# A change to a kernel

A Trainium2 kernel in Tile for eight cores. Each change is traced through the code before it is run; then its result is given, and at the end why.

## The inputs

From the reference program:

~~~python
kernel_name = 'mk_flamingo_gated_d1_seqx_r4_8085e8'
~~~

The reference program's inputs, by name, type and shape, before any split over the cores:

~~~text
x: bfloat16 [32, 100, 512]
ctx_1024: bfloat16 [32, 361, 256]
g_xattn: bfloat16 [1]
g_ffn: bfloat16 [1]
L0_xattn_Wq: bfloat16 [512, 2048]
L0_xattn_Wk: bfloat16 [256, 2048]
L0_xattn_Wv: bfloat16 [256, 2048]
L0_xattn_Wo: bfloat16 [2048, 512]
L0_xattn_gq: bfloat16 [128]
L0_xattn_gk: bfloat16 [128]
L0_ffn_w_gate: bfloat16 [2048, 512]
L0_ffn_w_up: bfloat16 [2048, 512]
L0_ffn_w_down: bfloat16 [512, 2048]
~~~

## The kernel

This version passes the check below.

~~~python
import math
import concourse.bass as bass
import concourse.tile as tile
from concourse import mybir
from concourse.masks import make_identity
F32 = mybir.dt.float32
BF16 = mybir.dt.bfloat16
ACT = mybir.ActivationFunctionType
ALU = mybir.AluOpType
AX = mybir.AxisListType
ALL = ("core_a", "core_b", "hbm")
GROUPS = [list(range(8))]
MAGIC = 12582912.0
NB, S, SKV, DIM, CD, H, D, FF = 4, 100, 361, 512, 256, 16, 128, 2048
CH = [(0, 128), (128, 128), (256, 105)]
NBUF = {"k": 2, "s": 2, "a": 2, "m": 1, "w": 1}
def input_shard_spec():
    return {
        "x": (ALL, None, None),
        "ctx_1024": (ALL, None, None),
        "L0_ffn_w_gate": (ALL, None),
        "L0_ffn_w_up": (ALL, None),
        "L0_ffn_w_down": (None, ALL),
    }
def kernel(tc: tile.TileContext, ins: dict, outs: list) -> None:
    nc = tc.nc
    V, A, P, T, SY = nc.vector, nc.scalar, nc.gpsimd, nc.tensor, nc.sync
    x, ctx = ins["x"], ins["ctx_1024"]
    out = outs[0]
    with tc.sbuf_pool(name="pp", bufs=1) as pp, tc.psum_pool(name="psum", bufs=1) as ps:
        wpool = tc.sbuf_pool(name="wp", bufs=1)
        wp = wpool.__enter__()
        def bank(tag, shape, dt=F32):
            return ps.tile(shape, dt, tag=tag, name="ps_" + tag, bufs=NBUF[tag])
        A.preload_act_table_set("natural_log_exp_and_others")
        x_sb = pp.tile([S, NB, DIM], BF16, name="x_sb")
        wo = pp.tile([128, H, DIM], BF16, name="wo")
        gat = pp.tile([128, 8, 3072], BF16, name="gat")
        loc = wp.tile([128, 3072], BF16, name="loc")
        wq = pp.tile([128, 4, H * D], BF16, name="wq")
        wk = pp.tile([128, 2, H * D], BF16, name="wk")
        wv = pp.tile([128, 2, H * D], BF16, name="wv")
        ctxn = pp.tile([128, NB, 3, CD], BF16, name="ctxn")
        ctxTs = {}
        xnT = pp.tile([128, 4, NB, S], BF16, name="xnT")
        g2 = pp.tile([128, 2], BF16, name="g2")
        gs = pp.tile([128, 1], F32, name="gs")
        gg = pp.tile([128, 2], BF16, name="gg")
        tgx = pp.tile([128, 2], F32, name="tgx")
        ws = pp.tile([128, 3], F32, name="ws")
        cst = pp.tile([128, 4], F32, name="cst")
        wgn = wp.tile([128, 2, DIM], BF16, name="wgn")
        wun = wp.tile([128, 2, DIM], BF16, name="wun")
        wdn = wp.tile([128, 4, 256], BF16, name="wdn")
        rdens = pp.tile([S, 16, 4], F32, name="rdens")
        mcx = pp.tile([S, NB], F32, name="mcx")
        x1 = pp.tile([S, NB, DIM], F32, name="x1")
        identf = pp.tile([128, 128], F32, name="identf")
        identb = pp.tile([128, 128], BF16, name="identb")
        make_identity(nc, identf[:])
        V.tensor_copy(identb[:], identf[:])
        wqv = ins["L0_xattn_Wq"][:, :].rearrange("(c p) n -> p c n", p=128)
        wkv = ins["L0_xattn_Wk"][:, :].rearrange("(c p) n -> p c n", p=128)
        wvv = ins["L0_xattn_Wv"][:, :].rearrange("(c p) n -> p c n", p=128)
        def ld_ctx(b, e):
            e.dma_start(out=ctxn[:, b, 0:2, :], in_=ctx[b, 0:256, :].rearrange("(j p) c -> p j c", p=128))
            e.dma_start(out=ctxn[0:105, b, 2, :], in_=ctx[b, 256:361, :])
        def ld_w(t, v, g):
            SY.dma_start(out=t[:, :, g * 512:(g + 1) * 512], in_=v[:, :, g * 512:(g + 1) * 512])
        A.dma_start(out=x_sb[:, 0, :], in_=x[0, :, :])
        ld_ctx(0, SY)
        ld_w(wk, wkv, 0)
        ld_w(wq, wqv, 0)
        A.dma_start(out=wgn[:], in_=ins["L0_ffn_w_gate"][:, :].rearrange("(j p) c -> p j c", p=128))
        P.dma_start(out=g2[:, 0:1], in_=ins["L0_xattn_gq"][:].rearrange("(p o) -> p o", o=1))
        P.dma_start(out=g2[:, 1:2], in_=ins["L0_xattn_gk"][:].rearrange("(p o) -> p o", o=1))
        P.dma_start(out=gg[:, 0:1], in_=ins["g_xattn"][:].rearrange("(p o) -> p o", p=1).broadcast_to([128, 1]))
        P.dma_start(out=gg[:, 1:2], in_=ins["g_ffn"][:].rearrange("(p o) -> p o", p=1).broadcast_to([128, 1]))
        ld_w(wk, wkv, 1)
        ld_w(wq, wqv, 1)
        ld_w(wv, wvv, 0)
        A.dma_start(out=wun[:], in_=ins["L0_ffn_w_up"][:, :].rearrange("(j p) c -> p j c", p=128))
        A.dma_start(out=wdn[:], in_=ins["L0_ffn_w_down"][:, :].rearrange("(j p) c -> p j c", p=128))
        for g in range(2, 4):
            ld_w(wk, wkv, g)
            ld_w(wq, wqv, g)
            ld_w(wv, wvv, g - 1)
        ld_w(wv, wvv, 3)
        SY.dma_start(out=x_sb[:, 1:4, :], in_=x[1:4, :, :].rearrange("b s d -> s b d"))
        for b in range(1, NB):
            ld_ctx(b, SY)
        SY.dma_start(out=wo[:], in_=ins["L0_xattn_Wo"][:, :].rearrange("(h p) n -> p h n", p=128))
        onesb = pp.tile([128, 1], BF16, name="onesb")
        V.memset(onesb[:], 1.0)
        onesf = pp.tile([128, 128], F32, name="onesf")
        V.memset(onesf[:], 1.0 / (FF * DIM))
        magic = pp.tile([128, 1], F32, name="magic")
        V.memset(magic[:], MAGIC)
        kqs = []
        for i in range(6):
            t = pp.tile([128, 384], BF16, name=f"kq{i}")
            V.memset(t[:, SKV:384], 0.0)
            kqs.append(t)
        def rsqrt(dst, src, scale):
            A.activation(dst, src, ACT.Ln, scale=scale, bias=1e-5)
            A.activation(dst, dst, ACT.Exp, scale=-0.5)
        def ln1(b):
            st = pp.tile([S, 6], F32, name="st", bufs=2)
            mv = pp.tile([S, 2], F32, name="mv", bufs=2)
            rs = pp.tile([S, 1], F32, name="rs", bufs=2)
            V.bn_stats(st[:], x_sb[:, b, :])
            V.bn_aggr(mv[:], st[:])
            rsqrt(rs[:], mv[:, 1:2], 1.0)
            xn = pp.tile([S, DIM], BF16, name="xn", bufs=2)
            V.tensor_scalar(xn[:], x_sb[:, b, :], mv[:, 0:1], rs[:], op0=ALU.subtract, op1=ALU.mult)
            pt = bank("s", [128, 4, S], BF16)
            for c in range(4):
                T.transpose(pt[:, c, :], xn[:, c * 128:(c + 1) * 128], identb[:S, :S])
            A.activation(xnT[:, :, b, :], pt[:], ACT.Copy)
        def ctx_t(b):
            pt = bank("s", [128, 2, 384], BF16)
            for c in range(2):
                for (o, n) in CH:
                    T.transpose(pt[:, c, o:o + n], ctxn[:n, b, o // 128, c * 128:(c + 1) * 128], identb[:n, :n])
            ctxTs[b] = pp.tile([128, 2, 384], BF16, name="ctxT", bufs=2)
            V.tensor_copy(ctxTs[b][:, :, 0:SKV], pt[:, :, 0:SKV])
        def bcast(dst, col, n=S):
            T.matmul(dst, col.broadcast_to([n, 128]), identb[:n, :n], start=True, stop=True)
        part = pp.tile([128, 3], F32, name="part")
        parts = pp.tile([128, 8, 3], F32, name="parts")
        thr = pp.tile([128, 6], F32, name="thr")
        def wabs():
            for i, w in enumerate((wgn, wun, wdn)):
                jk = wp.tile([128, 1024], BF16, name="jk", bufs=1)
                A.activation(jk[:], w[:].rearrange("p a b -> p (a b)"), ACT.Abs, accum_out=part[:, i:i + 1])
            with tc.collective(replica_groups=GROUPS, shared_outs=[parts[:]], sems=1) as cc:
                (recv,) = cc.sems
                inc = cc.remote_dma_broadcast_einops(parts[:], part[:], remote_sem=recv, repeat="R p f -> S p R f")
                cc.wait_inc(recv, inc, acquire=[parts[:]])
        def wquant():
            tot = pp.tile([128, 3], F32, name="tot")
            V.tensor_reduce(tot[:], parts[:].rearrange("p r f -> p f r"), axis=AX.X, op=ALU.add)
            pm = bank("w", [128, 3])
            T.matmul(pm[:], onesf[:], tot[:], start=True, stop=True)
            V.tensor_scalar(ws[:], pm[:], 1e-5, None, op0=ALU.max)
            V.tensor_scalar(thr[:, 0:3], ws[:], 0.5, None, op0=ALU.mult)
            V.tensor_scalar(thr[:, 3:6], ws[:], -0.5, None, op0=ALU.mult)
            V.tensor_scalar(cst[:, 0:1], ws[:, 0:1], -1.0, None, op0=ALU.mult)
            V.tensor_tensor(cst[:, 1:2], ws[:, 0:1], ws[:, 1:2], op=ALU.mult)
            V.tensor_scalar(cst[:, 2:3], ws[:, 2:3], 1.0 / 127.0, None, op0=ALU.mult)
        wts = []
        def wquant_v(i):
            w = (wgn, wun, wdn)[i]
            n0, n1 = w.shape[1], w.shape[2]
            lo = wp.tile([128, n0, n1], BF16, name="lo", bufs=1)
            wt = wp.tile([128, n0, n1], BF16, name="wt", bufs=2)
            V.tensor_scalar(lo[:], w[:], thr[:, 3 + i:4 + i], None, op0=ALU.is_lt)
            V.scalar_tensor_tensor(wt[:], w[:], thr[:, i:i + 1], lo[:], op0=ALU.is_gt, op1=ALU.subtract)
            wts.append(wt)
        def wquant_t(i):
            wt = wts[i]
            for half in range(2):
                pt = bank("w", [128, 4, 128], BF16)
                for d in range(4):
                    if i < 2:
                        T.transpose(pt[:, d, :], wt[:, half, d * 128:(d + 1) * 128], identb[:])
                    else:
                        T.transpose(pt[:, d, :], wt[:, d, half * 128:(half + 1) * 128], identb[:])
                if i < 2:
                    dst = loc[:, i * 1024:(i + 1) * 1024].rearrange("p (d e) -> p d e", d=4)[:, :, half * 128:(half + 1) * 128]
                else:
                    dst = loc[:, 2048 + half * 512:2048 + (half + 1) * 512].rearrange("p (d e) -> p d e", d=4)
                V.tensor_copy(dst, pt[:])
        def wgather():
            with tc.collective(replica_groups=GROUPS, shared_outs=[gat[:]], sems=1) as cc:
                (recv,) = cc.sems
                inc = cc.remote_dma_broadcast_einops(gat[:], loc[:], remote_sem=recv, repeat="R p f -> S p R f")
                cc.wait_inc(recv, inc, acquire=[gat[:]])
        U = [{} for _ in range(16)]
        oTs = {}
        def q_mm(u):
            b, g = u // 4, u % 4
            pq = bank("a", [128, 4, S])
            for hl in range(4):
                h = g * 4 + hl
                for c in range(4):
                    T.matmul(pq[:, hl, :], wq[:, c, h * D:(h + 1) * D], xnT[:, c, b, :], start=c == 0, stop=c == 3)
            qb = pp.tile([128, 4, S], BF16, name="qb", bufs=3)
            A.activation(qb[:], pq[:], ACT.Copy)
            q2 = pp.tile([128, 4, S], BF16, name="q2", bufs=2)
            V.tensor_tensor(q2[:], qb[:], qb[:], op=ALU.mult)
            U[u]["qb"], U[u]["q2"] = qb, q2
        def norms(u):
            m = U[u]["m"]
            for hl in range(4):
                T.matmul(m[:S, 12 + hl:13 + hl], U[u]["q2"][:, hl, :], onesb[:], start=True, stop=True)
            rk = pp.tile([128, 12], F32, name="rk", bufs=3)
            rsqrt(rk[:], m[:, 0:12], 1.0 / D)
            rf = pp.tile([S, 4], F32, name="rf", bufs=2)
            rq = pp.tile([S, 4], BF16, name="rq", bufs=2)
            A.activation(rf[:], m[:S, 12:16], ACT.Ln, scale=1.0 / D, bias=1e-5)
            A.activation(rq[:], rf[:], ACT.Exp, scale=-0.5)
            U[u]["rk"], U[u]["rq"] = rk, rq
        def q_norm(u):
            qb, rq = U[u]["qb"], U[u]["rq"]
            pb = bank("a", [128, 4, S])
            for hl in range(4):
                bcast(pb[:, hl, :], rq[:, hl:hl + 1])
            qn = pp.tile([128, 4, S], BF16, name="qn", bufs=2)
            V.scalar_tensor_tensor(qn[:], qb[:], gs[:], pb[:], op0=ALU.mult, op1=ALU.mult)
            U[u]["qn"] = qn
        def k_mm(u, hl):
            b, g = u // 4, u % 4
            h = g * 4 + hl
            if hl == 0:
                U[u]["kts"], U[u]["kqs"] = [], []
                U[u]["m"] = bank("m", [128, 20])
            pk = bank("k", [128, SKV])
            for c in range(2):
                T.matmul(pk[:], wk[:, c, h * D:(h + 1) * D], ctxTs[b][:, c, 0:SKV], start=c == 0, stop=c == 1)
            kt = pp.tile([128, SKV], BF16, name="kt", bufs=13)
            V.tensor_copy(kt[:], pk[:])
            kq = kqs[(u * 4 + hl) % 6]
            if hl == 0:
                A.activation(kq[:, 0:SKV], pk[:], ACT.Square)
            else:
                e = P if hl == 2 else V
                e.tensor_tensor(kq[:, 0:SKV], kt[:], kt[:], op=ALU.mult)
            U[u]["kts"].append(kt)
            U[u]["kqs"].append(kq)
        def k_ss(u, hl):
            for j in range(3):
                T.matmul(U[u]["m"][:, hl * 3 + j:hl * 3 + j + 1], U[u]["kqs"][hl][:, j * 128:(j + 1) * 128], onesb[:], start=True, stop=True)
        def score(u, hl):
            kts, rk, qn = U[u]["kts"], U[u]["rk"], U[u]["qn"]
            if hl == 0:
                U[u]["pT"] = pp.tile([128, 3, 4, S], BF16, name="pT", bufs=2)
            pT = U[u]["pT"]
            sc = bank("s", [128, 3, S])
            for j, (o, n) in enumerate(CH):
                T.matmul(sc[:n, j, :], kts[hl][:, o:o + n], qn[:, hl, :], start=True, stop=True)
            for j, (o, n) in enumerate(CH):
                A.activation(pT[:n, j, hl, :], sc[:n, j, :], ACT.Exp, scale=rk[:n, hl * 3 + j:hl * 3 + j + 1])
        def den(u):
            pT = U[u]["pT"]
            sm = pp.tile([128, 4, S], BF16, name="sm", bufs=2)
            P.tensor_tensor(sm[:], pT[:, 0], pT[:, 1], op=ALU.add)
            P.tensor_tensor(sm[0:105], sm[0:105], pT[0:105, 2], op=ALU.add)
            U[u]["sm"] = sm
        def den_mm(u):
            sm = U[u]["sm"]
            m = U[u + 3]["m"] if u + 3 < 16 else bank("m", [128, 20])
            for hl in range(4):
                T.matmul(m[:S, 16 + hl:17 + hl], sm[:, hl, :], onesb[:], start=True, stop=True)
            V.reciprocal(rdens[:, u, :], m[:S, 16:20])
            rd = pp.tile([S, 4], BF16, name="rd", bufs=2)
            V.tensor_copy(rd[:], rdens[:, u, :])
            U[u]["rd"] = rd
        def pv(u, c):
            b, pT = u // 4, U[u]["pT"]
            if c == 0:
                U[u]["am"] = pp.tile([128, 2, 4, S], BF16, name="am", bufs=2)
            pa = bank("a", [128, 4, S])
            for j, (o, n) in enumerate(CH):
                T.matmul(pa[:], ctxn[:n, b, j, c * 128:(c + 1) * 128], pT[:n, j, :, :], start=j == 0, stop=j == 2)
            if c == 0:
                V.tensor_copy(U[u]["am"][:, c], pa[:])
            else:
                A.activation(U[u]["am"][:, c], pa[:], ACT.Copy)
        def den_b(u):
            pb = bank("a", [128, 4, S])
            for hl in range(4):
                bcast(pb[:, hl, :], U[u]["rd"][:, hl:hl + 1])
            rb = pp.tile([128, 4, S], BF16, name="rb", bufs=2)
            A.activation(rb[:], pb[:], ACT.Copy)
            U[u]["rb"] = rb
        def o_mm(u):
            b, g = u // 4, u % 4
            po = bank("a", [128, 4, S])
            for hl in range(4):
                h = g * 4 + hl
                for c in range(2):
                    T.matmul(po[:, hl, :], wv[:, c, h * D:(h + 1) * D], U[u]["am"][:, c, hl, :], start=c == 0, stop=c == 1)
            if g == 0:
                oTs[b] = pp.tile([128, H, S], BF16, name="oT", bufs=2)
            V.tensor_tensor(oTs[b][:, g * 4:g * 4 + 4, :], po[:], U[u]["rb"][:], op=ALU.mult)
        F = [{} for _ in range(NB)]
        def wo_mm(b, i):
            if i == 0:
                F[b]["pw"] = bank("w", [S, DIM])
            pw = F[b]["pw"]
            for h in range(4 * i, 4 * i + 4):
                T.matmul(pw[:], oTs[b][:, h, :], wo[:, h, :], start=h == 0, stop=h == H - 1)
        def ln2(b):
            pw = F[b]["pw"]
            V.scalar_tensor_tensor(x1[:, b, :], pw[:], tgx[:S, 0:1], x_sb[:, b, :], op0=ALU.mult, op1=ALU.add)
            st = pp.tile([S, 6], F32, name="st2", bufs=2)
            mv = pp.tile([S, 2], F32, name="mv2", bufs=2)
            rs = pp.tile([S, 1], F32, name="rs2", bufs=2)
            V.bn_stats(st[:], x1[:, b, :])
            V.bn_aggr(mv[:], st[:])
            rsqrt(rs[:], mv[:, 1:2], 1.0)
            y = fp.tile([S, DIM], F32, name="y", bufs=1)
            V.tensor_scalar(y[:], x1[:, b, :], mv[:, 0:1], rs[:], op0=ALU.subtract, op1=ALU.mult)
            mx = pp.tile([S, 1], F32, name="mx", bufs=2)
            V.tensor_reduce(mx[:], y[:], axis=AX.X, op=ALU.max, apply_absolute_value=True)
            V.tensor_scalar(mcx[:, b:b + 1], mx[:], 1e-5, None, op0=ALU.max)
            r = pp.tile([S, 1], F32, name="r", bufs=2)
            V.reciprocal(r[:], mcx[:, b:b + 1])
            V.tensor_scalar(r[:], r[:], 127.0, None, op0=ALU.mult)
            yf = y
            A.activation(yf[:], y[:], ACT.Identity, scale=r[:], bias=magic[:S])
            xq = fp.tile([S, DIM], BF16, name="xq", bufs=2)
            V.tensor_scalar(xq[:], yf[:], MAGIC + 127.0, MAGIC, op0=ALU.min, op1=ALU.subtract)
            V.tensor_scalar(xq[:], xq[:], mcx[:, b:b + 1], 1.0 / 127.0, op0=ALU.mult, op1=ALU.mult)
            F[b]["xq"] = xq
        def xq_t(b):
            xq = F[b]["xq"]
            px = bank("s", [128, 4, S], BF16)
            for c in range(4):
                T.transpose(px[:, c, :], xq[:, c * 128:(c + 1) * 128], identb[:S, :S])
            xqT = fp.tile([128, 4, S], BF16, name="xqT", bufs=2)
            A.activation(xqT[:], px[:], ACT.Copy)
            F[b]["xqT"] = xqT
            F[b]["ht"] = fp.tile([128, 16, S], F32, name="ht", bufs=2)
            F[b]["m4"] = fp.tile([128, 4, S], F32, name="m4", bufs=2)
        def gate_up(b, f0, tag):
            xqT, ht = F[b]["xqT"], F[b]["ht"]
            pg = bank(tag, [128, 2, 2, S])
            for w in range(2):
                for i in range(2):
                    for d in range(4):
                        o = w * 1024 + d * 256 + i * 128
                        T.matmul(pg[:, w, i, :], gat[:, f0 // 2, o:o + 128], xqT[:, d, :], start=d == 0, stop=d == 3)
            sg = fp.tile([128, 2, S], F32, name="sg", bufs=3)
            up = fp.tile([128, 2, S], F32, name="up", bufs=3)
            A.activation(sg[:], pg[:, 0], ACT.Exp, scale=cst[:, 0:1])
            A.activation(up[:], pg[:, 1], ACT.Copy)
            V.tensor_tensor(up[:], up[:], pg[:, 0], op=ALU.mult)
            A.activation(sg[:], sg[:], ACT.Ln, bias=1.0)
            A.activation(sg[:], sg[:], ACT.Exp, scale=-1.0)
            P.tensor_tensor(ht[:, f0:f0 + 2, :], sg[:], up[:], op=ALU.mult)
            if f0 % 4 == 2:
                V.tensor_reduce(F[b]["m4"][:, f0 // 4, :], ht[:, f0 - 2:f0 + 2, :].rearrange("p f t -> p t f"), axis=AX.X, op=ALU.max, apply_absolute_value=True)
        def quant(b):
            pt = bank("s", [S, 4, 128])
            for i in range(4):
                T.transpose(pt[:, i, :], F[b]["m4"][:, i, :], identf[:])
            mh = pp.tile([S, 1], F32, name="mh", bufs=2)
            V.tensor_reduce(mh[:], pt[:], axis=AX.XY, op=ALU.max)
            V.tensor_scalar(mh[:], mh[:], cst[:S, 1:2], 1e-5, op0=ALU.mult, op1=ALU.max)
            rr = pp.tile([S, 1], F32, name="rr", bufs=2)
            V.reciprocal(rr[:], mh[:])
            mb = fp.tile([S, 128], F32, name="mb", bufs=2)
            V.tensor_scalar(rr[:], rr[:], 127.0, cst[:S, 1:2], op0=ALU.mult, op1=ALU.mult)
            V.tensor_copy(mb[:], rr[:].broadcast_to([S, 128]))
            so = pp.tile([S, 1], F32, name="so", bufs=2)
            V.tensor_scalar(so[:], mh[:], cst[:S, 2:3], tgx[:S, 1:2], op0=ALU.mult, op1=ALU.mult)
            F[b]["so"] = so
            F[b]["mb"] = mb
        def quant_b(b):
            ht, mb = F[b]["ht"], F[b]["mb"]
            pb = bank("s", [128, S])
            T.matmul(pb[:], mb[:], identf[:S, :S], start=True, stop=True)
            rb = fp.tile([128, 1, S], F32, name="rbh", bufs=2)
            V.tensor_copy(rb[:, 0, :], pb[:])
            hq = fp.tile([128, 16, S], BF16, name="hq", bufs=1)
            for f in range(0, 16, 4):
                hs = fp.tile([128, 4, S], F32, name="hs", bufs=2)
                V.tensor_tensor(hs[:], ht[:, f:f + 4, :], rb[:].broadcast_to([128, 4, S]), op=ALU.mult)
                V.tensor_scalar(hq[:, f:f + 4, :], hs[:], MAGIC, MAGIC, op0=ALU.add, op1=ALU.subtract)
            F[b]["hq"] = hq
        def down(b, i):
            if i == 0:
                F[b]["po"] = bank("w", [S, DIM])
            po, hq = F[b]["po"], F[b]["hq"]
            for f in range(4 * i, 4 * i + 4):
                o = 2048 + (f % 2) * 512
                T.matmul(po[:], hq[:, f, :], gat[:, f // 2, o:o + 512], start=f == 0, stop=f == 15)
        def out_b(b):
            po, so = F[b]["po"], F[b]["so"]
            ob = fp.tile([S, DIM], BF16, name="ob", bufs=2)
            V.scalar_tensor_tensor(ob[:], po[:], so[:], x1[:, b, :], op0=ALU.mult, op1=ALU.add)
            F[b]["ob"] = ob
        def send(b):
            ob = F[b]["ob"]
            ev = fp.tile([S, 8, DIM], BF16, name="ev", bufs=1)
            with tc.collective(replica_groups=GROUPS, shared_outs=[ev[:]], sems=1) as cc:
                (recv,) = cc.sems
                inc = cc.remote_dma_broadcast_einops(ev[:], ob[:], remote_sem=recv, repeat="R p f -> S p R f")
                cc.wait_inc(recv, inc, acquire=[ev[:]])
            SY.dma_start(out=out[:, :, :].rearrange("(r b) s d -> b s r d", r=8)[b], in_=ev[:])
        ET = mybir.EngineType
        fp = None
        plan = {}
        def at(t, *fs):
            plan.setdefault(t, []).extend(fs)
        def open_fp():
            nonlocal fp
            wpool.__exit__(None, None, None)
            fpool = tc.sbuf_pool(name="fp", bufs=1, reuse_waits="tile")
            fp = fpool.__enter__()
            return fpool
        late = []
        for u in range(16):
            t = 4 * u
            at(t + 6, lambda u=u: den_mm(u))
            for hl in range(4):
                at(t + hl, lambda u=u, hl=hl: score(u, hl))
                if u >= 2:
                    at(t - 8 + hl, lambda u=u, hl=hl: k_mm(u, hl))
                    late.append((t - 6 + hl, lambda u=u, hl=hl: k_ss(u, hl)))
            if u >= 2:
                at(t - 6, lambda u=u: q_mm(u))
                late.append((t - 3, lambda u=u: norms(u)))
            if u >= 1:
                at(t - 1, lambda u=u: q_norm(u))
            at(t + 3, lambda u=u: den(u))
            at(t + 5, lambda u=u: pv(u, 0))
            at(t + 6, lambda u=u: pv(u, 1))
            at(t + 7, lambda u=u: den_b(u))
            at(t + 8, lambda u=u: o_mm(u))
        for t, f in late:
            at(t, f)
        for b in range(1, NB):
            at(16 * b - 12, lambda b=b: ln1(b))
            at(16 * b - 11, lambda b=b: ctx_t(b))
        at(3, wquant)
        for i in range(3):
            at(3 + 2 * i, lambda i=i: wquant_v(i))
            at(6 + 2 * i, lambda i=i: wquant_t(i))
        at(10, wgather)
        def plan_ffn(b, wo_t, ln_t, gate_t, tags, quant_t, down_t):
            for i in range(4):
                at(wo_t[i], lambda i=i: wo_mm(b, i))
            at(wo_t[3], lambda: ln2(b))
            at(ln_t, lambda: xq_t(b))
            for i in range(8):
                at(gate_t[i], lambda i=i: gate_up(b, 2 * i, tags[i % len(tags)]))
            at(quant_t, lambda: quant(b))
            at(quant_t + 1, lambda: quant_b(b))
            for i in range(4):
                at(down_t[i], lambda i=i: down(b, i))
            at(down_t[3], lambda: out_b(b))
            at(down_t[3] + 1, lambda: send(b))
        R = range
        for b in range(2):
            B0 = 16 * b + 21
            plan_ffn(b, R(B0, B0 + 4), B0 + 8, R(B0 + 9, B0 + 17), "kwkwkwkk", B0 + 18, R(B0 + 21, B0 + 25))
        plan_ffn(2, R(53, 57), 62, [65, 66, 67, 68, 70, 71, 72, 73], "ks", 76, [78, 79, 80, 81])
        plan_ffn(3, [61, 63, 66, 69], 74, R(75, 83), "ksa", 84, R(86, 90))
        with tc.manual_schedule(engines={ET.PE}):
            V.scalar_tensor_tensor(gs[:], g2[:, 0:1], 1.0 / math.sqrt(D), g2[:, 1:2], op0=ALU.mult, op1=ALU.mult)
            A.activation(tgx[:], gg[:], ACT.Exp, scale=2.0)
            V.tensor_scalar(tgx[:], tgx[:], 1.0, None, op0=ALU.add)
            V.reciprocal(tgx[:], tgx[:])
            V.tensor_scalar(tgx[:], tgx[:], -2.0, 1.0, op0=ALU.mult, op1=ALU.add)
            ln1(0)
            ctx_t(0)
            for u in range(2):
                for hl in range(4):
                    k_mm(u, hl)
                    if u == 1 and hl == 1:
                        norms(0)
                q_mm(u)
                for hl in range(4):
                    k_ss(u, hl)
                if u == 0:
                    wabs()
            q_norm(0)
            norms(1)
            fpool = None
            for t in range(max(plan) + 1):
                if t == 13:
                    fpool = open_fp()
                for f in plan.get(t, []):
                    f()
        fpool.__exit__(None, None, None)
~~~

## The check

Each version is built for the chip and then run in the instruction-level simulator with its race detector on. The run must end, and the outputs must be finite and agree with the reference within bounds. A version can fail by a data race, a semaphore race, a deadlock, NaN or inf, wrong values, a read of memory that it has not written, or a refusal by the build. The simulator fills memory that was never written with NaN and refuses most reads of bytes that still belong to an earlier tile. Tile gives a tile its slot at its first write; tiles of one tag take their slots in the order in which the code first writes them, while other ready work may be reordered; a deadlock over slots is found when the kernel is built.

## Change 1, to the kernel above

~~~diff
--- before.py
+++ after.py
@@ -57,8 +57,8 @@
         x1 = pp.tile([S, NB, DIM], F32, name="x1")
         identf = pp.tile([128, 128], F32, name="identf")
         identb = pp.tile([128, 128], BF16, name="identb")
-        make_identity(nc, identf[:])
-        V.tensor_copy(identb[:], identf[:])
+        make_identity(nc, identb[:])
+        V.tensor_copy(identf[:], identb[:])
         wqv = ins["L0_xattn_Wq"][:, :].rearrange("(c p) n -> p c n", p=128)
         wkv = ins["L0_xattn_Wk"][:, :].rearrange("(c p) n -> p c n", p=128)
         wvv = ins["L0_xattn_Wv"][:, :].rearrange("(c p) n -> p c n", p=128)
@@ -71,7 +71,6 @@
         ld_ctx(0, SY)
         ld_w(wk, wkv, 0)
         ld_w(wq, wqv, 0)
-        A.dma_start(out=wgn[:], in_=ins["L0_ffn_w_gate"][:, :].rearrange("(j p) c -> p j c", p=128))
         P.dma_start(out=g2[:, 0:1], in_=ins["L0_xattn_gq"][:].rearrange("(p o) -> p o", o=1))
         P.dma_start(out=g2[:, 1:2], in_=ins["L0_xattn_gk"][:].rearrange("(p o) -> p o", o=1))
         P.dma_start(out=gg[:, 0:1], in_=ins["g_xattn"][:].rearrange("(p o) -> p o", p=1).broadcast_to([128, 1]))
@@ -79,8 +78,9 @@
         ld_w(wk, wkv, 1)
         ld_w(wq, wqv, 1)
         ld_w(wv, wvv, 0)
-        A.dma_start(out=wun[:], in_=ins["L0_ffn_w_up"][:, :].rearrange("(j p) c -> p j c", p=128))
-        A.dma_start(out=wdn[:], in_=ins["L0_ffn_w_down"][:, :].rearrange("(j p) c -> p j c", p=128))
+        SY.dma_start(out=wgn[:], in_=ins["L0_ffn_w_gate"][:, :].rearrange("(j p) c -> p j c", p=128))
+        SY.dma_start(out=wun[:], in_=ins["L0_ffn_w_up"][:, :].rearrange("(j p) c -> p j c", p=128))
+        SY.dma_start(out=wdn[:], in_=ins["L0_ffn_w_down"][:, :].rearrange("(j p) c -> p j c", p=128))
         for g in range(2, 4):
             ld_w(wk, wkv, g)
             ld_w(wq, wqv, g)
@@ -101,6 +101,15 @@
             t = pp.tile([128, 384], BF16, name=f"kq{i}")
             V.memset(t[:, SKV:384], 0.0)
             kqs.append(t)
+        cur = [0]
+        def cp(dst, src, e):
+            if e == "x":
+                e = "v" if cur[0] in hot else "a"
+            if e == "a":
+                A.activation(dst, src, ACT.Copy)
+            else:
+                V.tensor_copy(dst, src)
+        hot = set()
         def rsqrt(dst, src, scale):
             A.activation(dst, src, ACT.Ln, scale=scale, bias=1e-5)
             A.activation(dst, dst, ACT.Exp, scale=-0.5)
@@ -186,7 +195,7 @@
                 for c in range(4):
                     T.matmul(pq[:, hl, :], wq[:, c, h * D:(h + 1) * D], xnT[:, c, b, :], start=c == 0, stop=c == 3)
             qb = pp.tile([128, 4, S], BF16, name="qb", bufs=3)
-            A.activation(qb[:], pq[:], ACT.Copy)
+            cp(qb[:], pq[:], "x")
             q2 = pp.tile([128, 4, S], BF16, name="q2", bufs=2)
             V.tensor_tensor(q2[:], qb[:], qb[:], op=ALU.mult)
             U[u]["qb"], U[u]["q2"] = qb, q2
@@ -221,7 +230,7 @@
             kt = pp.tile([128, SKV], BF16, name="kt", bufs=13)
             V.tensor_copy(kt[:], pk[:])
             kq = kqs[(u * 4 + hl) % 6]
-            if hl == 0:
+            if (hl == 0 or hl == 3) and cur[0] not in hot:
                 A.activation(kq[:, 0:SKV], pk[:], ACT.Square)
             else:
                 e = P if hl == 2 else V
@@ -263,10 +272,7 @@
             pa = bank("a", [128, 4, S])
             for j, (o, n) in enumerate(CH):
                 T.matmul(pa[:], ctxn[:n, b, j, c * 128:(c + 1) * 128], pT[:n, j, :, :], start=j == 0, stop=j == 2)
-            if c == 0:
-                V.tensor_copy(U[u]["am"][:, c], pa[:])
-            else:
-                A.activation(U[u]["am"][:, c], pa[:], ACT.Copy)
+            cp(U[u]["am"][:, c], pa[:], "x" if c == 0 else "a")
         def den_b(u):
             pb = bank("a", [128, 4, S])
             for hl in range(4):
@@ -300,14 +306,14 @@
             V.bn_stats(st[:], x1[:, b, :])
             V.bn_aggr(mv[:], st[:])
             rsqrt(rs[:], mv[:, 1:2], 1.0)
-            y = fp.tile([S, DIM], F32, name="y", bufs=1)
-            V.tensor_scalar(y[:], x1[:, b, :], mv[:, 0:1], rs[:], op0=ALU.subtract, op1=ALU.mult)
+            y = fp.tile([S, DIM], F32, name="y", bufs=2)
+            V.tensor_scalar(y[:], x1[:, b, :], mv[:, 0:1], None, op0=ALU.subtract)
             mx = pp.tile([S, 1], F32, name="mx", bufs=2)
             V.tensor_reduce(mx[:], y[:], axis=AX.X, op=ALU.max, apply_absolute_value=True)
-            V.tensor_scalar(mcx[:, b:b + 1], mx[:], 1e-5, None, op0=ALU.max)
+            V.tensor_scalar(mcx[:, b:b + 1], mx[:], rs[:], 1e-5, op0=ALU.mult, op1=ALU.max)
             r = pp.tile([S, 1], F32, name="r", bufs=2)
             V.reciprocal(r[:], mcx[:, b:b + 1])
-            V.tensor_scalar(r[:], r[:], 127.0, None, op0=ALU.mult)
+            V.tensor_scalar(r[:], r[:], 127.0, rs[:], op0=ALU.mult, op1=ALU.mult)
             yf = y
             A.activation(yf[:], y[:], ACT.Identity, scale=r[:], bias=magic[:S])
             xq = fp.tile([S, DIM], BF16, name="xq", bufs=2)
@@ -340,14 +346,21 @@
             A.activation(sg[:], sg[:], ACT.Ln, bias=1.0)
             A.activation(sg[:], sg[:], ACT.Exp, scale=-1.0)
             P.tensor_tensor(ht[:, f0:f0 + 2, :], sg[:], up[:], op=ALU.mult)
-            if f0 % 4 == 2:
-                V.tensor_reduce(F[b]["m4"][:, f0 // 4, :], ht[:, f0 - 2:f0 + 2, :].rearrange("p f t -> p t f"), axis=AX.X, op=ALU.max, apply_absolute_value=True)
+            m4 = F[b]["m4"]
+            if f0 in (2, 6, 10):
+                V.tensor_reduce(m4[:, f0 // 4, :], ht[:, f0 - 2:f0 + 2, :].rearrange("p f t -> p t f"), axis=AX.X, op=ALU.max, apply_absolute_value=True)
+            if f0 == 12:
+                V.tensor_reduce(m4[:, 3, :], ht[:, 12:14, :].rearrange("p f t -> p t f"), axis=AX.X, op=ALU.max, apply_absolute_value=True)
+                V.tensor_tensor(m4[:, 0:2, :], m4[:, 0:2, :], m4[:, 2:4, :], op=ALU.max)
+                V.tensor_tensor(m4[:, 0, :], m4[:, 0, :], m4[:, 1, :], op=ALU.max)
+            if f0 == 14:
+                V.tensor_reduce(m4[:, 3, :], ht[:, 14:16, :].rearrange("p f t -> p t f"), axis=AX.X, op=ALU.max, apply_absolute_value=True)
+                V.tensor_tensor(m4[:, 0, :], m4[:, 0, :], m4[:, 3, :], op=ALU.max)
         def quant(b):
-            pt = bank("s", [S, 4, 128])
-            for i in range(4):
-                T.transpose(pt[:, i, :], F[b]["m4"][:, i, :], identf[:])
+            pt = bank("s", [S, 128])
+            T.transpose(pt[:], F[b]["m4"][:, 0, :], identf[:])
             mh = pp.tile([S, 1], F32, name="mh", bufs=2)
-            V.tensor_reduce(mh[:], pt[:], axis=AX.XY, op=ALU.max)
+            V.tensor_reduce(mh[:], pt[:], axis=AX.X, op=ALU.max)
             V.tensor_scalar(mh[:], mh[:], cst[:S, 1:2], 1e-5, op0=ALU.mult, op1=ALU.max)
             rr = pp.tile([S, 1], F32, name="rr", bufs=2)
             V.reciprocal(rr[:], mh[:])
@@ -401,64 +414,63 @@
             fpool = tc.sbuf_pool(name="fp", bufs=1, reuse_waits="tile")
             fp = fpool.__enter__()
             return fpool
-        late = []
         for u in range(16):
             t = 4 * u
-            at(t + 6, lambda u=u: den_mm(u))
             for hl in range(4):
                 at(t + hl, lambda u=u, hl=hl: score(u, hl))
                 if u >= 2:
-                    at(t - 8 + hl, lambda u=u, hl=hl: k_mm(u, hl))
-                    late.append((t - 6 + hl, lambda u=u, hl=hl: k_ss(u, hl)))
+                    at(t - 8 + hl + 0.2, lambda u=u, hl=hl: k_mm(u, hl))
+                    at(t - 6 + hl + 0.7, lambda u=u, hl=hl: k_ss(u, hl))
             if u >= 2:
-                at(t - 6, lambda u=u: q_mm(u))
-                late.append((t - 3, lambda u=u: norms(u)))
+                at(t - 8 + 0.5, lambda u=u: q_mm(u))
+                at(t - 3 + 0.75, lambda u=u: norms(u))
             if u >= 1:
-                at(t - 1, lambda u=u: q_norm(u))
-            at(t + 3, lambda u=u: den(u))
-            at(t + 5, lambda u=u: pv(u, 0))
-            at(t + 6, lambda u=u: pv(u, 1))
-            at(t + 7, lambda u=u: den_b(u))
-            at(t + 8, lambda u=u: o_mm(u))
-        for t, f in late:
-            at(t, f)
+                at(t - 1 + 0.1, lambda u=u: q_norm(u))
+            at(t + 3.9, lambda u=u: den(u))
+            at(t + 5.5, lambda u=u: pv(u, 0))
+            at(t + 6.1, lambda u=u: pv(u, 1))
+            at(t + 6.6, lambda u=u: den_mm(u))
+            at(t + 8.1, lambda u=u: den_b(u))
+            at(t + 9.1, lambda u=u: o_mm(u))
         for b in range(1, NB):
             at(16 * b - 12, lambda b=b: ln1(b))
             at(16 * b - 11, lambda b=b: ctx_t(b))
         at(3, wquant)
         for i in range(3):
-            at(3 + 2 * i, lambda i=i: wquant_v(i))
-            at(6 + 2 * i, lambda i=i: wquant_t(i))
-        at(10, wgather)
-        def plan_ffn(b, wo_t, ln_t, gate_t, tags, quant_t, down_t):
+            at(3 + i, lambda i=i: wquant_v(i))
+            at(7 + 1.5 * i, lambda i=i: wquant_t(i))
+        at(10.8, wgather)
+        def plan_ffn(b, wo_t, ln_t, gate_t, tags, quant_t, qb_t, down_t):
             for i in range(4):
-                at(wo_t[i], lambda i=i: wo_mm(b, i))
-            at(wo_t[3], lambda: ln2(b))
-            at(ln_t, lambda: xq_t(b))
+                at(wo_t[i] + 0.3, lambda i=i: wo_mm(b, i))
+            at(wo_t[3] + 0.3, lambda: ln2(b))
+            at(ln_t + 0.3, lambda: xq_t(b))
             for i in range(8):
-                at(gate_t[i], lambda i=i: gate_up(b, 2 * i, tags[i % len(tags)]))
-            at(quant_t, lambda: quant(b))
-            at(quant_t + 1, lambda: quant_b(b))
+                at(gate_t[i] + 0.3, lambda i=i: gate_up(b, 2 * i, tags[i % len(tags)]))
+                hot.update((int(gate_t[i]), int(gate_t[i]) + 1))
+            at(quant_t + 0.3, lambda: quant(b))
+            at(qb_t + 0.3, lambda: quant_b(b))
             for i in range(4):
-                at(down_t[i], lambda i=i: down(b, i))
-            at(down_t[3], lambda: out_b(b))
-            at(down_t[3] + 1, lambda: send(b))
+                at(down_t[i] + 0.3, lambda i=i: down(b, i))
+            at(down_t[3] + 0.4, lambda: out_b(b))
+            at(down_t[3] + 1.4, lambda: send(b))
         R = range
         for b in range(2):
-            B0 = 16 * b + 21
-            plan_ffn(b, R(B0, B0 + 4), B0 + 8, R(B0 + 9, B0 + 17), "kwkwkwkk", B0 + 18, R(B0 + 21, B0 + 25))
-        plan_ffn(2, R(53, 57), 62, [65, 66, 67, 68, 70, 71, 72, 73], "ks", 76, [78, 79, 80, 81])
-        plan_ffn(3, [61, 63, 66, 69], 74, R(75, 83), "ksa", 84, R(86, 90))
+            B0 = 16 * b + 22
+            plan_ffn(b, R(B0, B0 + 4), B0 + 7, R(B0 + 8, B0 + 16), "kwkwkwkk", B0 + 18, B0 + 19, R(B0 + 21, B0 + 25))
+        plan_ffn(2, [53.5, 54, 54.5, 55], 60, [61, 61.5, 62, 63, 63.5, 64, 65, 66], "ks", 68, 69, [70, 70.5, 71, 71.5])
+        plan_ffn(3, [64, 65, 66, 69.5], 74, R(75, 83), "ksa", 84, 85, R(86, 90))
         with tc.manual_schedule(engines={ET.PE}):
             V.scalar_tensor_tensor(gs[:], g2[:, 0:1], 1.0 / math.sqrt(D), g2[:, 1:2], op0=ALU.mult, op1=ALU.mult)
             A.activation(tgx[:], gg[:], ACT.Exp, scale=2.0)
             V.tensor_scalar(tgx[:], tgx[:], 1.0, None, op0=ALU.add)
             V.reciprocal(tgx[:], tgx[:])
             V.tensor_scalar(tgx[:], tgx[:], -2.0, 1.0, op0=ALU.mult, op1=ALU.add)
-            ln1(0)
             ctx_t(0)
             for u in range(2):
                 for hl in range(4):
+                    if u == 0 and hl == 1:
+                        ln1(0)
                     k_mm(u, hl)
                     if u == 1 and hl == 1:
                         norms(0)
@@ -470,9 +482,10 @@
             q_norm(0)
             norms(1)
             fpool = None
-            for t in range(max(plan) + 1):
-                if t == 13:
+            for t in sorted(plan):
+                cur[0] = int(t)
+                if t >= 13 and fpool is None:
                     fpool = open_fp()
-                for f in plan.get(t, []):
+                for f in plan[t]:
                     f()
         fpool.__exit__(None, None, None)
~~~

### Trace

1. Hunks in order.
- Identity: `make_identity` fills `identb`; `identf` becomes the copy.
- DMA: `wgn`, `wun`, `wdn` move from `A` to `SY`, `wgn` also later in the list.
- New `cur`, `hot`, `cp`: Python choice of engine for copies.
- `q_mm`: `qb` copy goes through `cp`. `k_mm`: hl 3 also squares on `A` outside `hot`; hl 0 leaves `A` inside it. `pv`: copy of c 0 through `cp`.
- `ln2`: `y` bufs 1 to 2, holds x minus mean; `rs` moves into `mcx` and `r`.
- `gate_up`, `quant`: `m4` folded to row 0; one transpose into [S, 128].
- Plan: fractional times, `late` gone, `wquant_v` at 3, 4, 5, `wquant_t` at 7, 8.5, 10, FFN times moved.
- Preamble: `ctx_t(0)` and `k_mm(0,0)` before `ln1(0)`; loop over `sorted(plan)`.

2. Identity. Zero and one are exact in bf16, so `V.tensor_copy(identf[:], identb[:])` gives an exact F32 identity. Every transpose follows both writes in the code, and Tile tracks them. The inside of `make_identity` is not printed; a bf16 target is an ordinary SBUF operand.

3. DMA. The three tiles are still written whole, before `wabs` reads them. The loads have equal source and destination dtype and no transpose, so they suit the HWDGE queue of SY. Readers wait for completion through Tile, not through queue order.

4. `cp` and `hot`. Are the names bound before use? `hot = set()` precedes every call; `plan_ffn` fills it before the loop; in the preamble `cur[0]` is 0 and the smallest hot value is 30. Both engines may read PSUM and write bf16 in SBUF. `A.activation(kq[:, 0:SKV], pk[:], ACT.Square)` for hl 3 writes the same columns as before; columns 361 to 383 keep the zero memset.

5. `ln2` numbers. `mcx = max(mx*rs, 1e-5)`, then `r = 127/mcx*rs`. With y = x1 - mean, `y*r + MAGIC` equals the normalised value times 127/mcx plus MAGIC. `rs` is positive, so the absolute maximum scales with it. `rs[:]` is an F32 [S,1] pointer scalar beside an immediate, legal in `tensor_scalar`. `rs2` has two slots, used once per b. Only rounding differs.

6. Space: `y` grows by 2048 B per partition. Does it still fit?
- `pp`, large tiles: x_sb 4096, wo 16384, gat 49152, wq 16384, wk and wv 16384, ctxn 6144, xnT 3200, x1 8192: 119936.
- `pp`, constants: identf 512, identb 256, onesf 512, six kq 4608, rdens 256, and at 32 B padding g2, gs, gg, tgx, ws, cst, mcx, onesb, magic 288: 126368.
- `pp`, LN and weights: st, mv, rs 192, xn 2048, ctxT 3072, part, thr, tot 96, parts 96: 131872.
- `pp`, attention: qb 2400, q2 1600, rk 192, rf and rq 128, qn 1600, kt 13*736 = 9568, pT 4800, sm 1600, rd 64, am 3200, rb 1600, oT 6400: 165024. Small FFN tiles 512: 165536.
- `fp`: y 4096, xq 2048, xqT 1600, ht 12800, m4 3200, sg and up 4800, mb 1024, rbh 832, hq 3200, hs 3200, ob 2048, ev 8192: 47040.
- Total 212576. The Trainium skill's SBUF page gives 224 KiB less 16 KiB of descriptor scratch, about 208 KiB, so about 212,800. It fits by about 250 B. Any unseen builder constant of more than that would break it; no printed line shows one. `wp` is about 20 KiB and gone before `fp`.

7. `m4`. i runs 0..7, f0 = 0, 2, ..., 14. f0 2, 6, 10 fill rows 0, 1, 2 from ht 0:4, 4:8, 8:12. f0 12 fills row 3 from ht 12:14, folds rows 2:4 into 0:2, then row 1 into 0. f0 14 rewrites row 3 from ht 14:16 and folds it into row 0. Row 0 covers all sixteen. Every row is written before it is read, and all work is on `V` with Tile's dependencies. In `quant`, [128,100] transposed with `identf` gives [100,128], 512 B in one bank; the X reduce covers all of it.

8. `wt` has two slots. `wquant_v(2)` now comes at 5 and `wquant_t(0)` at 7. Does the third `wt` block the transposes that free the first? Its `scalar_tensor_tensor` on `V` needs the release of wt(0), so the four-transpose halves at 7. Those need wt(0), `w` after `V` read `pm`, and earlier PE work. PE work between 5 and 7 needs `V` work that stands after the blocked write in the code: the `V.reciprocal` of `den_mm(0)`, which reads bank `m` before `k_ss(3, 0)` writes it. Only PE is under `manual_schedule(engines={ET.PE})`; `V` is free to run that other ready work first. `lo` has one slot, but lo(2) is the last of its tag, and lo(1) needs only slot two of `wt`. No cycle. wt(2) is complete before `wquant_t(2)` at 10 and `wgather` at 10.8; the pool closes at 13.

9. Bank `m`, one slot. `den_mm(u)` at 4u+6.6 first-writes m of u+3, created in Python at 4u+4.2. The previous tile ends with `norms(u+2)` at 4u+5.75. `k_ss(u+3)` runs 4u+6.7 to 4u+9.7, `norms(u+3)` at 4u+9.75, after the last `k_ss` by 0.05. Trip u=0: m(3) at 4.2, norms(2) 5.75, den_mm 6.6. Middle u=6: m(9) at 28.2, norms(8) 29.75, den_mm 30.6. Last u=13..15 take fresh tiles at 58.6, after norms(15) at 57.75. Closed.

10. Bank `w`, one slot. b=0: wo 22.3 to 25.3 with `ln2`; gates 31.3, 33.3, 35.3. b=1 wo 38.3 to 41.3. down(0) 43.3 to 46.3, `out_b` 46.4, before gate(1) at 47.3, 49.3, 51.3. wo(2) 53.8 to 55.3; down(1) 59.3 to 62.3, out 62.4; wo(3) 64.3 to 69.8; down(2) 70.3 to 71.8, out 71.9; down(3) 86.3. No accumulation is interrupted.

11. Attention tags. qb: q_mm(u) 4u-7.5 to q_norm 4u-0.9, two live of three. q2: until norms 4u-2.25, next-but-one at 4u+0.5. kt: k_mm(n) at n-7.8, score at n; thirteen suffice. kq: the sixth-next write at n-1.8 follows k_ss at n-5.3. qn: q_norm(u+1) 4u+3.1. pT: pv 4u+6.1 before 4u+8. am: o_mm(u) 4u+9.1 before pv(u+2) 4u+13.5. rd and rb: den_mm 6.6, den_b 8.1, o_mm 9.1.

12. Producers of the FFN. o_mm(4b+3) at 16b+21.1 precedes wo at 16b+22.3. b=2: 53.1 before 53.8. b=3: o_mm 57.1, 61.1, 65.1, 69.1 against wo 64.3, 65.3, 66.3, 69.8. hq, one slot: quant_b 41.3, 57.3, 69.3, 85.3 against the last down 46.3, 62.3, 71.8. ht: gate(2) 61.3 after quant_b(0).

13. Preamble and sends. `k_mm(0,0)` needs `ctx_t(0)` only; `q_mm(0)` follows `ln1(0)`. ln1(b) at 16b-12 precedes q_mm(4b) at 16b-7.5. ev's one slot is handed on through each collective and its output DMA; the sends keep the order 0, 1, 2, 3 on all cores.

14. Nothing found. Riskiest access: the early wt(2) write, closed by `manual_schedule(engines={ET.PE})` fixing only PE; then the about 250 B left by `y` with two slots. The forecast is a pass, with a build refusal or slot deadlock as the residual risk.

Verdict before the run: it passes the check (chance of passing: 77 in 100).

### Result

The version passed the check.

## Why change 1 passed

A near version deadlocked:

~~~text
concourse.bass_interp.DeadlockException: Deadlock detected!
Tile ps_w_3244 (needed by I-3245, InstMatmult from kernel.py::299) is waiting for a slot of tag 'w' of pool 'psum' (bufs=1); all of that tag's slots are held by ps_w_3162.
If the tiles on a line above must be live at the same time, raise bufs= for their tag or give some of them another tag.
Core 0, ins I-3246, InstMatmult from kernel.py::299 deadlocked waiting for instruction I-3245, InstMatmult from kernel.py::299 to start in instruction I-3246
Core 0, ins I-3247, InstMatmult from kernel.py::299 deadlocked waiting for instruction I-3246, InstMatmult from kernel.py::299 to start in instruction I-3247
[cut]
~~~

From that version to this one:

~~~diff
--- before.py
+++ after.py
@@ -460,5 +460,5 @@
             plan_ffn(b, R(B0, B0 + 4), B0 + 7, R(B0 + 8, B0 + 16), "kwkwkwkk", B0 + 18, B0 + 19, R(B0 + 21, B0 + 25))
         plan_ffn(2, [53.5, 54, 54.5, 55], 60, [61, 61.5, 62, 63, 63.5, 64, 65, 66], "ks", 68, 69, [70, 70.5, 71, 71.5])
-        plan_ffn(3, [61, 63, 66, 69.5], 74, R(75, 83), "ksa", 84, 85, R(86, 90))
+        plan_ffn(3, [64, 65, 66, 69.5], 74, R(75, 83), "ksa", 84, 85, R(86, 90))
         with tc.manual_schedule(engines={ET.PE}):
             V.scalar_tensor_tensor(gs[:], g2[:, 0:1], 1.0 / math.sqrt(D), g2[:, 1:2], op0=ALU.mult, op1=ALU.mult)
~~~

The tightest place is tag "w" of the psum pool, `NBUF` "w": 1, shared by `wo_mm` and `down`. For b=1, B0 is 38, so `down(1, i)` stands at 59.3, 60.3, 61.3 and 62.3, and `out_b(1)`, the reader that frees the bank, at 62.4. `plan_ffn(3, [64, 65, 66, 69.5], ...)` makes the first `wo_mm(3, 0)` at 64.3, after that reader.

The near version had 61 there. At 61.3 the plan runs `down(1, 2)`, then `wo_mm(3, 0)`, which needs a fresh "w" tile while `down(1, 3)` and `out_b(1)` are still to come. PE is under `tc.manual_schedule(engines={ET.PE})`, so its order is the written one: the new matmul waits for the slot, and the matmul that leads to its release stands behind it. The message says `ps_w_3244` waits and `ps_w_3162` holds. By the hunk headers line 299 is the `T.matmul(pw[:], ...)` of `wo_mm`, and only the `wo_mm` times of b=3 differ from the version that passed, so the waiting tile is `pw` of b=3, and the tile that holds the bank at 61.3 in the plan is `po` of b=1. The rule comes from the code and the message.

The kernel before the change also began with 61, but there B0 was 37: `down(1, 3)` and `out_b(1)` stood at 61 and were planned before `wo_mm(3, 0)`.

At the other end, `wo_mm(3, 3)` and `ln2(3)` at 69.8 precede `down(2, 0)` at 70.3.

On a chip. No chip run of this version is shown, and a pass in the simulator leaves that open.

The trace in hindsight. The forecast was right. Step 10 decided it: its recounted times, down(1) to 62.3, `out_b` 62.4 and wo(3) from 64.3, are exactly the gap that the near version lacked. It did not spell out the PE order that makes an overlap fatal, and step 14 ranked the `wt` slot as riskier. One detail of step 9 is wrong without harm: only u=13 takes its fresh m tile at 58.6, while u=14 and u=15 take theirs at 62.6 and 66.6, all after `norms(15)`. The result settles for this build the space doubt of step 6 (212576 of about 212,800 bytes), the unseen inside of `make_identity` in step 2 and the early third `wt` of step 8. Step 8 leaned on the scheduler running other `V` work first.

To carry over. When planned times move in a kernel whose PE order is fixed, list for each one-slot PSUM tag every tile's first write and last reader, and check that no tile's first matmul stands before a matmul that the holder's release still needs.
